# A change to a kernel

A Trainium2 kernel in raw Bass. Each change is traced through the code before it is run; then its result is given, and at the end why.

## The inputs

From the reference program:

~~~python
kernel_name = 'mk_cond_resid_d4_seqx_r4_c012d0'
~~~

The reference program's inputs, by name, type and shape:

~~~text
x: float32 [64, 64, 512]
itok_B_0_15: int32 [64]
itok_B_0_6: int32 [64]
itok_Bx257_0_4111: int32 [64, 257]
itok_B_37_3939: int32 [64]
itok_B_0_7: int32 [64]
fside_8xS_0: float32 [8, 64]
L0_cond_W: float32 [16, 512, 512]
L0_cond_b: float32 [16, 512]
L1_cond_W: float32 [512, 512]
L1_cond_A: float32 [8, 16, 512]
L1_cond_Bm: float32 [8, 512, 16]
L1_cond_scalings: float32 [8]
L2_cond_Wq: float32 [512, 512]
L2_cond_Wk: float32 [256, 512]
L2_cond_Wv: float32 [256, 512]
L2_cond_Wo: float32 [512, 512]
L2_cond_q_norm_scale: float32 [64]
L2_cond_k_norm_scale: float32 [64]
L2_cond_k_blocks: float32 [4112, 4, 16, 64]
L2_cond_v_blocks: float32 [4112, 4, 16, 64]
L3_cond_weights: float32 [8, 64, 64]
~~~

## The kernel

This version passes the check below. Parts that the changes do not touch are left out, as marked.

~~~python
import concourse.bass as bass
from concourse import mybir
from contextlib import ExitStack
F32 = mybir.dt.float32
F32R = mybir.dt.float32r
I32 = mybir.dt.int32
ALU = mybir.AluOpType
ACT = mybir.ActivationFunctionType
AX = mybir.AxisListType
NB, T, D = 64, 64, 512
P = 128
DC = D // P
NP = NB // 2
NE, NA, RANK, NS = 16, 8, 16, 8
H, G, HD = 8, 4, 64
GP = G // 2
BLK, NSLOT, NBLK = 16, 257, 4112
WIN = 256
NK = WIN + T
KVD = 2 * G * HD
WSLOT = (WIN + T) // BLK + 1
WHALF = (WSLOT + 1) // 2
NWIN = 254
RUNS = T // BLK + 1
NRUN = NB * RUNS
REAL_COLS = (0, 12, 12 + RUNS * BLK, 12 + RUNS * BLK + NRUN, 13 + RUNS * BLK + NRUN)
REALS = REAL_COLS[4] + 2 * HD
PREP_STEP = NP - 22
MERGE_PARTS = 4
ROW_STEP = NP - 5
EPS = 1e-6
NONE = 60000
BIG = float(2.0 ** 100)
NEGLEN = WIN + WSLOT * BLK
BITS = 9
PAIR = 2
ROWLEN = NK + 2 ** BITS
KV_SLOTS = 8
KV_AHEAD = 2
KV_EARLY = 4
PACE = 3
PV_INCS = 1
WARM, WARM_X, WARM_T, WARM_Q, WARM_KEYS = 9, 6, 6, 24, 26
OWN = P
BANK = 512
# ... lines 46 to 50 left out
def build(nc, a):
    ctx = ExitStack()
    with ctx:
        def sb(name, shape, dt=F32, scope=ctx):
            return scope.enter_context(nc.sbuf_tensor(name, shape, dt))
        def sem(name):
            return ctx.enter_context(nc.semaphore(name))
        old_pairs = a["kvrows"].rearrange("(q r) n -> q (r n)", r=PAIR)
        new_rows = nc.dram_tensor("new_rows", (NB * T, KVD), F32).ap()
        x2_dram = nc.dram_tensor("x2_dram", (NP, P, D), F32).ap()
        q_dram = nc.dram_tensor("q_dram", (NB, P, GP * P), F32).ap()
        writer = nc.dram_tensor("writer", (NBLK, BLK), I32).ap()
        tok_dram = nc.dram_tensor("tok_dram", (NB, RUNS * BLK), F32).ap()
        blk_dram = nc.dram_tensor("blk_dram", (NB, RUNS), F32).ap()
# ... lines 65 to 93 left out
        cnt = sb("cnt", [P, 3])
        wr_idx = sb("wr_idx", [P, 3], I32)
        table_i = sb("table_i", [P, WHALF, BLK], I32)
        win_both = sb("win_both", [P, WHALF], I32)
        rows = [sb(f"rows{i}", [P, ROWLEN]) for i in range(2)]
        shifted = sb("shifted", [P, ROWLEN])
        bits = sb("bits", [P, BITS])
        none_i = sb("none_i", [P, NBLK * BLK // P], I32)
        ring = sb("ring", [P, KV_SLOTS * 3 * KVD])
        w0 = ring[:, 0:4 * DC * D].rearrange("p (s n) -> p s n", s=4)
        xt = ring[:, XT0:ROT0].rearrange("p (s c t) -> p s c t", s=2, c=DC)
        rot_a, rot_b, rot = (ring[:, ROT0 + 12 * HD * i:ROT0 + 12 * HD * (i + 1)].rearrange("p (g d) -> p g d", d=HD) for i in range(3))
        tab = ring[:, TAB0:CS0].rearrange("p (s w f n) -> p s w f n", s=2, w=2, f=4)
        cs = ring[:, CS0:].rearrange("p (s n) -> p s n", s=2)
        kv = ring[:, :].rearrange("p (s c n) -> p s c n", s=KV_SLOTS, c=3)
        x_in = sb("x_in", [P, 2, D])
        bias_in = sb("bias_in", [P, 2, D])
        xb = x_in
        x1 = sb("x1", [P, 2, D])
        xam = sb("xam", [P, 2, P])
        x2 = sb("x2", [P, 2, D])
        sq = sb("sq", [P, 12, HD])
        ss = sb("ss", [P, 2, 12])
        rms = sb("rms", [P, 2, 12])
        q_rot = sb("q_rot", [P, 2, D])
        kv_out = sb("kv_out", [P, 2, KVD])
        q_t = sb("q_t", [P, 2, 2, DC, T])
        stage = sb("stage", [P, DC * (2 * D + KVD)])
        w1_stage = stage[:, 0:DC * D].rearrange("p (c n) -> p c n", c=DC)
        wqkv_stage = stage[:, DC * D:].rearrange("p (c n) -> p c n", c=DC)
        wo_stage = w1_stage
        tok_row = stage[:, 0:NRUN * BLK].rearrange("p (r o) -> p r o", o=BLK)
        with ExitStack() as first:
            w1_hi, w1_lo = (sb(n, [P, DC, D], F32R, first) for n in ("w1_hi", "w1_lo"))
            wqkv_hi, wqkv_lo = (sb(n, [P, DC, D + KVD], F32R, first) for n in ("wqkv_hi", "wqkv_lo"))
            lora_a = sb("lora_a", [P, DC, P], F32, first)
            lora_b = sb("lora_b", [P, D], F32, first)
            x1t = sb("x1t", [P, DC, P], F32, first)
            x1t_hi, x1t_lo, x2t_hi, x2t_lo = (sb(n, [P, DC, P], F32R, first) for n in ("x1t_hi", "x1t_lo", "x2t_hi", "x2t_lo"))
        q_in = sb("q_in", [P, 4, GP, P])
        wo_hi, wo_lo = (sb(n, [P, DC, D], F32R) for n in ("wo_hi", "wo_lo"))
        kt = sb("kt", [P, 2, GP, T + NK])
        big = sb("big", [P, 2 * 2 * G * NK])
        sm = big[:, 0:2 * G * NK].rearrange("p (s g n) -> p s g n", s=2, g=G)
        prob = big[:, 2 * G * NK:].rearrange("p (s n) -> p s n", s=2)
        mask = sb("mask", [P, 2, T + NK])
        neg_max = sb("neg_max", [P, 2, G])
        row_sum = sb("row_sum", [P, 2, G])
        recip = sb("recip", [P, 2, G])
        pt = sb("pt", [P, 2, 2, 2, P])
        pt2 = sb("pt2", [P, 2, P])
        ot_hi, ot_lo = (sb(n, [P, 2, DC, P], F32R) for n in ("ot_hi", "ot_lo"))
        x2_in, x3, x4 = x_in, bias_in, x1
        bd = sb("bd", [P, 2, P])
        sbias = sb("sbias", [P, 2, 1])
        banks = ctx.enter_context(nc.psum_tensor("banks", [P, 8 * BANK], F32))
        ps = [banks[:, BANK * i:BANK * (i + 1)] for i in range(8)]
        ps_l0, ps_t2, ps_t3, ps_t1, ps_q, ps_kv, ps_la, ps_l1 = ps
        ps_s = [banks[:, n:n + NK] for n in S0]
        ps_kt, ps_pt, ps_pt2, ps_x = ps[3], ps[4:6], ps[6][:, 0:GP * P], ps[7]
        ps_o = ps[6][:, GP * P:2 * GP * P]
        ps_last, ps_mix = ps[0:2], ps[2:4]
        ld_ids, ld_small, ld_ident, ld_la, ld_w1, ld_lb, ld_wq, ld_wkv, ld_late, ld_wo = (sem(n) for n in (
            "ld_ids", "ld_small", "ld_ident", "ld_la", "ld_w1", "ld_lb", "ld_wq", "ld_wkv", "ld_late", "ld_wo"))
        cols_i, win_idx_ready, win_loaded = sem("cols_i"), sem("win_idx_ready"), sem("win_loaded")
        dv = sem("dv")
        pool_set, gains_ready = sem("pool_set"), sem("gains_ready")
        runs_stored, runs_loaded, none_stored = sem("runs_stored"), sem("runs_loaded"), sem("none_stored")
        merged_ready, writer_stored, table_loaded = sem("merged_ready"), sem("writer_stored"), sem("table_loaded")
        rows_ready, idx_t, idx_ready = sem("rows_ready"), sem("idx_t"), sem("idx_ready")
        ld_in = [sem(f"ld_in{i}") for i in range(2)]
        ld_xt = [sem(f"ld_xt{i}") for i in range(2)]
        ld_w0 = [sem(f"ld_w0{i}") for i in range(4)]
        ld_first, ld_rope = sem("ld_first"), sem("ld_rope")
        l0_done, t1_done, la_done, h_done = sem("l0_done"), sem("t1_done"), sem("la_done"), sem("h_done")
        t2_done, qkv_done, t3_done = sem("t2_done"), sem("qkv_done"), sem("t3_done")
        x1_ready, xam_ready, x2_ready = sem("x1_ready"), sem("xam_ready"), sem("x2_ready")
        ss_ready, ab_ready = sem("ss_ready"), sem("ab_ready")
        wo_hi_ready, wo_lo_ready, othi_ready = sem("wo_hi_ready"), sem("wo_lo_ready"), sem("othi_ready")
        w_hi_ready, w1_lo_ready, wqkv_lo_ready = sem("w_hi_ready"), sem("w1_lo_ready"), sem("wqkv_lo_ready")
        x1hi_ready, x1lo_ready, x2hi_ready, x2lo_ready = (sem(n) for n in ("x1hi_ready", "x1lo_ready", "x2hi_ready", "x2lo_ready"))
        x1t_ready, qt_ready, sqv_ready = sem("x1t_ready"), sem("qt_ready"), sem("sqv_ready")
        xb_ready, tab_ready, rms_a, rms_ready = sem("xb_ready"), sem("tab_ready"), sem("rms_a"), sem("rms_ready")
        rot_sum, rot_ready = sem("rot_sum"), sem("rot_ready")
        kv_done, sqk_ready, v_ready, k_last, q_last = (sem(n) for n in ("kv_done", "sqk_ready", "v_ready", "k_last", "q_last"))
        st_x2 = [sem(f"st_x2{i}") for i in range(2)]
        st_kv = [sem(f"st_kv{i}") for i in range(2)]
        st_q = [sem(f"st_q{i}") for i in range(2)]
        ld_q = [sem(f"ld_q{i}") for i in range(4)]
        ld_pair = [sem(f"ld_pair{i}") for i in range(2)]
        g_old = [sem(f"g_old{i}") for i in range(KV_SLOTS)]
        g_new = [sem(f"g_new{i}") for i in range(KV_SLOTS)]
        s_shared, s_done, kt_done, pt_done, pv_done = sem("s_shared"), sem("s_done"), sem("kt_done"), sem("pt_done"), sem("pv_done")
        wo_done, l3_done = sem("wo_done"), sem("l3_done")
        ld_mask = sem("ld_mask")
        mask_ready, sm_ready, recip_ready = sem("mask_ready"), sem("sm_ready"), sem("recip_ready")
        pt0_ready, pt1_ready, pt2_ready, ot_ready = sem("pt0_ready"), sem("pt1_ready"), sem("pt2_ready"), sem("ot_ready")
        x3_ready, x4_ready = sem("x3_ready"), sem("x4_ready")
        e_ready, kt_ready, prob_ready = sem("e_ready"), sem("kt_ready"), sem("prob_ready")
        st_out = [sem(f"st_out{i}") for i in range(2)]
        SMALL_DMAS = 2
        IN_DMAS = 5
        TOK_PARTS = 4
        PAIR_DMAS = 5
        def loop(eng, step, slots, first, end, last):
            for n in range(first):
                step(n, n // slots, n % slots)
            with eng.Fori(first // slots, last // slots) as j:
                for s in range(slots):
                    step(j * slots + s, j, s)
            for n in range(last, end):
                step(n, n // slots, n % slots)
        COLUMN_PARTS, WHOLE = ((0, D // 2), (D // 2, D)), ((0, D),)
        def is_last(pair):
            return isinstance(pair, int) and pair == NP - 1
        def on(n, lag, count):
            return not isinstance(n, int) or 0 <= n - lag < count
        def wait(eng, semaphore, value):
            if not isinstance(value, int) or value > 0:
                eng.wait_ge(semaphore, value)
        waits_passed = {"pool": sem("pool_waits_passed"), "dve": sem("dve_waits_passed")}
        def wait_alone(eng, name, semaphore, value):
            wait(eng, semaphore, value)
            if not isinstance(value, int):
                eng.sem_inc(waits_passed[name], 1)
        block = ctx.enter_context(nc.Block())
        @block.sync
        def _(sp):
# ... lines 222 to 312 left out
            def load_queries(b, s):
                wait(sp, s_done, b * G - 3 * G if not isinstance(b, int) or b >= 4 else 0)
                if isinstance(b, int) and b == NB - 2:
                    sp.wait_ge(st_q[1], NP // 2 * 16)
                sp.dma_start(q_in[:, s, :, :].rearrange("p g m -> p (g m)"),
                             q_dram[bass.ds(b, 1)].rearrange("o p n -> (o p) n")).then_inc(ld_q[s], 16)
# ... lines 319 to 321 left out
                if on(b, -2, NB):
                    load_queries(b + 2, (s + 2) % 4)
                if s % 2 == 0 and on(b, 6, NB):
                    k, t = (b // 2 if isinstance(b, int) else j * 2 + s // 2) - 3, 1 - s // 2
                    for i, (n0, n1) in enumerate(COLUMN_PARTS if is_last(k) else WHOLE):
                        sp.wait_ge(x4_ready, k + 1 + i)
                        sp.dma_start(a["out"][bass.ds(k, 1), :, n0:n1].rearrange("o p d -> (o p) d"), x4[:, t, n0:n1]).then_inc(st_out[t], 16)
                if s % 2 == 0 and on(b, 2, NB):
                    k, t = (b // 2 if isinstance(b, int) else j * 2 + s // 2) - 1, 1 - s // 2
                    wait(sp, x4_ready, k - 1)
                    sp.dma_start(x2_in[:, t, :], x2_dram[bass.ds(k, 1)].rearrange("o p d -> (o p) d")).then_inc(ld_pair[t], 16)
                    for h in range(2):
                        u = sp.value_load(ids_sb[0:1, 1, bass.ds(k * 2 + h, 1)], min_val=0, max_val=NS - 1)
                        sp.dma_start(bd[T * h:T * h + T, t, T * h:T * h + T],
                                     a["w3"][bass.ds(u, 1)].rearrange("o c d -> (o c) d")).then_inc(ld_pair[t], 16)
                        sp.dma_start(sbias[T * h:T * h + T, t, :],
                                     a["b3"][bass.ds(u, 1)].rearrange("o d n -> (o d) n")).then_inc(ld_pair[t], 16)
            loop(sp, phase_two, 4, 8, NB + 6, NB - 4)
            for t in range(2):
                sp.wait_ge(st_out[t], (NP // 2 + (len(COLUMN_PARTS) - 1 if t == (NP - 1) % 2 else 0)) * 16)
                sp.wait_ge(st_kv[t], NP // 2 * 16)
            sp.wait_ge(writer_stored, 48)
            sp.wait_ge(none_stored, 16)
        @block.gpsimd
        def _(pool):
            nc.gpsimd.memset(none_i[:, :], NONE).then_inc(pool_set, 1)
            nc.gpsimd.memset(neg_half[:, :], -0.5).then_inc(pool_set, 1)
            pool.wait_ge(win_idx_ready, 1)
            for w in range(2):
                pool.indirect_dma_start(out=win_i[:, w, :], out_offset=None, in_=a["windows"],
                                        in_offset=bass.IndirectOffsetOnAxis(ap=icol[:, 4 + w:5 + w], axis=0)).then_inc(win_loaded, 16)
            def store_writers():
                pool.wait_ge(none_stored, 16)
                pool.wait_ge(merged_ready, 1)
                for m in range(3):
                    n = P if m < 2 else NB
                    pool.indirect_dma_start(out=writer, out_offset=bass.IndirectOffsetOnAxis(ap=wr_idx[0:n, m:m + 1], axis=0),
                                            in_=merged_i[0:n, m, :], in_offset=None,
                                            bounds_check=NBLK - 1, oob_is_err=False).then_inc(writer_stored, 16)
            def load_writers(w0, w1):
                pool.wait_ge(writer_stored, 48)
                pool.wait_ge(cols_i, 1)
                for w in range(w0, min(w1, WHALF)):
                    pool.indirect_dma_start(out=table_i[:, w, :], out_offset=None, in_=writer,
                                            in_offset=bass.IndirectOffsetOnAxis(ap=win_both[:, w:w + 1], axis=0)).then_inc(
                                                table_loaded, 16)
            def sum_x_bias(k, j, s):
                pool.wait_ge(ld_in[s], IN_DMAS * 16 * (j + 1) - (2 * 16 if isinstance(s, int) and s == 0 else 0))
                nc.gpsimd.tensor_tensor(xb[:, s, :], x_in[:, s, :], bias_in[:, s, :], ALU.add).then_inc(xb_ready, 1)
            SIDE = {PREP_STEP + 3 * MERGE_PARTS: store_writers}
            for n in range(3):
                SIDE[PREP_STEP + 3 * MERGE_PARTS + 1 + n] = lambda n=n: load_writers(4 * n, 4 * n + 4)
            def phase_one(k, j, s):
                if on(k, 2, NP):
                    pool.wait_ge(ss_ready, k - 1)
                    nc.gpsimd.tensor_tensor(rms[:, s, :], ss[:, s, :], neg_half[:, :], ALU.pow).then_inc(rms_ready, 1)
                    pool.wait_ge(ab_ready, k - 1)
                    wait(pool, rot_ready, k - 2)
                    nc.gpsimd.tensor_tensor(rot[:, :, :], rot_a[:, :, :], rot_b[:, :, :], ALU.add).then_inc(rot_sum, 1)
                    pool.wait_ge(rot_sum, k - 1)
                    pool.wait_ge(rms_ready, k - 1)
                    wait(pool, t3_done, k - 3)
                    wait(pool, st_kv[s], 16 * (j - 1))
                    nc.gpsimd.tensor_tensor(q_rot[:, s, :].rearrange("p (g d) -> p g d", d=HD), rot[:, 0:8, :],
                                            rms[:, s, 0:8].unsqueeze(2).to_broadcast([P, 8, HD]), ALU.mult)
                    nc.gpsimd.tensor_tensor(kv_out[:, s, 0:256].rearrange("p (g d) -> p g d", d=HD), rot[:, 8:12, :],
                                            rms[:, s, 8:12].unsqueeze(2).to_broadcast([P, 4, HD]), ALU.mult).then_inc(rot_ready, 1)
                if isinstance(k, int) and k == 2:
# ... lines 390 to 392 left out
                if on(k, 0, NP):
                    wait(pool, ab_ready, k - 1)
                    if isinstance(k, int) and k == 0:
                        pool.wait_ge(ld_rope, 2 * 16)
                    nc.gpsimd.tensor_tensor(tab[:, s, :, :, :].rearrange("p w f n -> p w (f n)"),
                                            gains[:, :, :, :].rearrange("p w f n -> p w (f n)"),
                                            cs[:, s, :].unsqueeze(1).to_broadcast([P, 2, P]), ALU.mult).then_inc(tab_ready, 1)
# ... lines 400 to 403 left out
            def gather_old(b):
                s = b % KV_SLOTS
                if b >= KV_SLOTS:
                    pool.wait_ge(pv_done, PV_INCS * (b - KV_SLOTS + 1))
                if s == ROT0 // (3 * KVD) and b < KV_SLOTS:
                    pool.wait_ge(q_last, 1)
                n = b - KV_AHEAD - PACE + 1
                if n >= 0:
                    pool.wait_ge(s_done, G * n + 2)
                pool.indirect_dma_start(out=kv[:, s, 0:PAIR, :].rearrange("p c n -> p (c n)"), out_offset=None, in_=old_pairs,
                                        in_offset=bass.IndirectOffsetOnAxis(ap=idx[:, b, 0:1], axis=0)).then_inc(g_old[s], 16)
            def gather_first():
                pool.wait_ge(idx_ready, 1)
                pool.wait_ge(l0_done, NP)
                for b in range(KV_EARLY):
                    gather_old(b)
            SIDE[NP - 1] = gather_first
            loop(pool, phase_one, 2, 4, NP + 1, PREP_STEP)
            def last_pow(g0, g1, count):
                t = (NP - 1) % 2
                pool.wait_ge(ss_ready, count)
                nc.gpsimd.tensor_tensor(rms[:, t, g0:g1], ss[:, t, g0:g1], neg_half[:, g0:g1], ALU.pow).then_inc(rms_ready, 1)
            last_pow(8, 12, NP)
            pool.wait_ge(h_done, NP)
            pool.wait_ge(qkv_done, NP)
            nc.gpsimd.memset(bd[:, :, :], 0.0).then_inc(pool_set, 1)
            last_pow(0, 8, NP + 1)
            pool.wait_ge(rot_ready, NP - 1)
            pool.wait_ge(tab_ready, NP)
            def gather_new(b):
# ... lines 434 to 437 left out
                if n > 0:
                    pool.wait_ge(pt_done, 3 * n)
                pool.indirect_dma_start(out=kv[0:OWN, s, 2, :], out_offset=None, in_=new_rows,
                                        in_offset=bass.IndirectOffsetOnAxis(ap=idx[0:OWN, b, 3:4], axis=0)).then_inc(g_new[s], 16)
                pool.wait_ge(g_old[s], 16 * (b // KV_SLOTS + 1))
                for c in range(2):
# ... lines 444 to 447 left out
                    if n >= 0 and c == 1:
                        pool.wait_ge(prob_ready, G * n + 2)
                    pool.indirect_dma_start(out=kv[:, s, c, :], out_offset=None, in_=new_rows,
                                            in_offset=bass.IndirectOffsetOnAxis(ap=idx[:, b, 1 + c:2 + c], axis=0),
                                            bounds_check=NB * T - 1, oob_is_err=False).then_inc(g_new[s], 16)
            for s in range(2):
                pool.wait_ge(st_kv[s], NP // 2 * 16)
            gather_new(0)
            for b in range(1, NB):
                gather_new(b)
                if KV_EARLY <= b + KV_AHEAD < NB:
                    gather_old(b + KV_AHEAD)
        @block.tensor
        def _(pe):
            def keep_warm(count):
                for _ in range(count):
                    nc.tensor.transpose(ps_l0[:, 0:P], ident[:, :], ident[:, :])
            def warm_up(count):
                for _ in range(count):
                    nc.tensor.matmul(ps_l1[:, 0:P], none_i[:, 0:P].bitcast(F32), none_i[:, P:2 * P].bitcast(F32), start=True, stop=True)
            def experts(k, j, s):
                pe.wait_ge(ld_xt[s], 16 * (j + 1))
# ... lines 470 to 477 left out
                for c in range(DC):
# ... lines 479 to 481 left out
                    for h in range(2):
                        last = nc.tensor.matmul(ps_l0[T * h:T * h + T, :], xt[:, s, c, T * h:T * h + T],
                                                w0[:, 2 * s + h, c * D:(c + 1) * D], start=(c == 0), stop=(c == DC - 1))
                last.then_inc(l0_done, 1)
                if isinstance(k, int) and k == 0:
                    warm_up(WARM_X)
            def transpose_x2(k, r):
                pe.wait_ge(x2_ready, k)
                wait(pe, x2lo_ready, k - 1)
                for c in range(DC):
                    last = nc.tensor.transpose(ps_t2[:, c * P:(c + 1) * P], x2[:, r, c * P:(c + 1) * P], ident[:, :])
                last.then_inc(t2_done, 1)
            def project_inputs(k):
                if isinstance(k, int) and k == NP:
# ... lines 496 to 498 left out
                    for ps_out, n0, done in ((ps_kv, D, kv_done), (ps_q, 0, qkv_done)):
                        for x_part, w_part in ((x2t_hi, wqkv_hi), (x2t_hi, wqkv_lo), (x2t_lo, wqkv_hi)):
                            if x_part is x2t_lo:
                                pe.wait_ge(x2lo_ready, k)
                            for c in range(DC):
                                last = nc.tensor.matmul(ps_out[:, :], x_part[:, c, :], w_part[:, c, n0:n0 + D],
                                                        start=(c == 0 and x_part is x2t_hi and w_part is wqkv_hi),
                                                        stop=(c == DC - 1 and x_part is x2t_lo))
                        last.then_inc(done, 1)
                elif on(k, 1, NP):
                    pe.wait_ge(x2hi_ready, k)
# ... lines 510 to 513 left out
                    for ps_out, n0 in ((ps_q, 0), (ps_kv, D)):
                        if isinstance(k, int) and k == 1 and n0 == D:
                            pe.wait_ge(w_hi_ready, 3)
                        for c in range(DC):
                            nc.tensor.matmul(ps_out[:, :], x2t_hi[:, c, :], wqkv_hi[:, c, n0:n0 + D], start=(c == 0), stop=False)
                    pe.wait_ge(x2lo_ready, k)
                    if isinstance(k, int) and k == 1:
                        pe.wait_ge(wqkv_lo_ready, 1)
                    for ps_out, n0 in ((ps_q, 0), (ps_kv, D)):
                        if isinstance(k, int) and k == 1 and n0 == D:
                            pe.wait_ge(wqkv_lo_ready, 2)
                        for c in range(DC):
                            nc.tensor.matmul(ps_out[:, :], x2t_lo[:, c, :], wqkv_hi[:, c, n0:n0 + D], start=False, stop=False)
                        for c in range(DC):
                            last = nc.tensor.matmul(ps_out[:, :], x2t_hi[:, c, :], wqkv_lo[:, c, n0:n0 + D], start=False, stop=(c == DC - 1))
                    last.then_inc(qkv_done, 1)
            def transpose_queries(k, s):
                if isinstance(k, int) and k == NP + 1:
                    pe.wait_ge(q_last, 1)
                else:
                    pe.wait_ge(rot_ready, k - 1)
                wait(pe, qt_ready, k - 2)
                for c in range(DC):
                    last = nc.tensor.transpose(ps_t3[:, c * P:(c + 1) * P], q_rot[:, s, c * P:(c + 1) * P], ident[:, :])
                last.then_inc(t3_done, 1)
            def phase_one(k, j, s):
                r = 1 - s
# ... lines 541 to 549 left out
                if isinstance(k, int) and k == NP - 1:
                    pe.wait_ge(rows_ready, 1)
                    pe.wait_ge(xam_ready, NP - 1)
                    for c in range(2):
                        nc.tensor.transpose(ps_la[:, (1 + c) * P:(2 + c) * P], rows[0][:, c:WIN:PAIR], ident[:, :])
                    nc.tensor.transpose(ps_la[:, P + WIN:], rows[0][:, WIN:WIN + P], ident[:, :]).then_inc(idx_t, 1)
                if on(k, 2, NP) and not (isinstance(k, int) and k == NP):
                    transpose_queries(k, s)
                if on(k, 0, NP):
# ... lines 559 to 562 left out
                    for c in range(DC):
                        last = nc.tensor.transpose(ps_t1[:, c * P:(c + 1) * P], x1[:, s, c * P:(c + 1) * P], ident[:, :])
                    last.then_inc(t1_done, 1)
                    if isinstance(k, int) and k == 0:
                        warm_up(WARM_T)
# ... lines 568 to 573 left out
                if on(k, 0, NP):
# ... lines 575 to 580 left out
                    for c in range(DC):
                        last = nc.tensor.matmul(ps_la[:, 0:P], lora_a[:, c, :], x1t[:, c, :], start=(c == 0), stop=(c == DC - 1))
                    last.then_inc(la_done, 1)
                    wait(pe, x2_ready, k)
                    if isinstance(k, int) and k == 0:
# ... lines 586 to 589 left out
                    for x_part, w_part in ((x1t_hi, w1_hi), (x1t_hi, w1_lo), (x1t_lo, w1_hi)):
                        for c in range(DC):
                            nc.tensor.matmul(ps_l1[:, :], x_part[:, c, :], w_part[:, c, :],
                                             start=(c == 0 and x_part is x1t_hi and w_part is w1_hi), stop=False)
                    pe.wait_ge(xam_ready, k + 1)
                    if isinstance(k, int) and k == 0:
                        pe.wait_ge(ld_lb, 16)
                    nc.tensor.matmul(ps_l1[:, :], xam[:, s, :], lora_b[:, :], start=False, stop=True).then_inc(h_done, 1)
            loop(pe, phase_one, 2, 4, NP + 2, NP - 2)
            pe.wait_ge(idx_ready, 1)
# ... lines 600 to 604 left out
            def transpose_keys(b, j, s, p):
                if p == 0:
                    pe.wait_ge(g_old[s], 16 * (j + 1))
                    pe.wait_ge(g_new[s], 48 * (j + 1))
                wait(pe, kt_ready, 2 * b + p)
                for c in range(2):
                    nc.tensor.transpose(ps_kt[:, T + c * P:T + (c + 1) * P], kv[:, s, c, p * P:(p + 1) * P], ident[:, :])
                last = nc.tensor.transpose(own_kt, kv[:, s, 2, p * P:(p + 1) * P], ident[:, :])
                last.then_inc(kt_done, 1)
            keep_warm(WARM_KEYS)
            for p in range(GP):
                transpose_keys(0, 0, 0, p)
            def phase_two(b, j, s):
# ... lines 618 to 621 left out
                def scores():
# ... lines 623 to 625 left out
                    def piece(g, n0, n1):
                        r0, k0 = HD * (g % 2), T * (1 - g % 2)
                        return nc.tensor.matmul(banks[:, S0[g] + n0:S0[g] + n1], q_in[r0:r0 + HD, s % 4, g // 2, :],
                                                kt[r0:r0 + HD, s % 2, g // 2, k0 + n0:k0 + n1], start=True, stop=True)
                    piece(2, BANK - NK, NK).then_inc(s_shared, 1)
                    piece(1, 0, NK).then_inc(s_done, 1)
# ... lines 632 to 636 left out
                def transpose_probs():
                    for p, copied in ((0, pt0_ready), (1, pt1_ready)):
                        pe.wait_ge(prob_ready, G * b - G + 2 * p + 2)
                        wait(pe, copied, b - 1)
                        for q in range(2):
                            for c in range(2):
                                last = nc.tensor.transpose(ps_pt[p][:, (q * 2 + c) * P:(q * 2 + c + 1) * P],
                                                           prob[:, r % 2, (5 * p + 3 * q + c) * P:(5 * p + 3 * q + c + 1) * P], ident[:, :])
                        last.then_inc(pt_done, 1)
                    wait(pe, pt2_ready, b - 1)
                    wait(pe, ot_ready, b - 1)
                    for p in range(GP):
                        last = nc.tensor.transpose(ps_pt2[:, p * P:(p + 1) * P], prob[:, r % 2, (5 * p + 2) * P:(5 * p + 3) * P], ident[:, :])
                    last.then_inc(pt_done, 1)
                def values():
                    pe.wait_ge(pt0_ready, b)
                    pe.wait_ge(pt1_ready, b)
                    pe.wait_ge(pt2_ready, b)
                    wait(pe, ot_ready, b - 1)
                    for p in range(GP):
                        for c in range(2):
                            for q in range(2):
                                v0 = G * HD + (2 * p + q) * HD
                                nc.tensor.matmul(ps_o[HD * q:HD * q + HD, p * P:(p + 1) * P], kv[:, r, c, v0:v0 + HD], pt[:, p, q, c, :],
                                                 start=(c == 0 and p == 0), stop=False, skip_group_check=True)
                    for p in range(GP):
                        for q in range(2):
                            v0 = G * HD + (2 * p + q) * HD
                            last = nc.tensor.matmul(ps_o[HD * q:HD * q + HD, p * P:(p + 1) * P], kv[T * q:T * q + T, r, 2, v0:v0 + HD],
                                                    pt2[T * q:T * q + T, p, :], start=False, stop=(p == GP - 1), skip_group_check=True)
                    last.then_inc(pv_done, 1)
                def project(chunks, out, n0=0, n1=D):
                    for c in chunks:
                        for n, (o_part, w_part) in enumerate(((ot_hi, wo_hi), (ot_hi, wo_lo), (ot_lo, wo_hi))):
                            last = nc.tensor.matmul(out[:, n0:n1], o_part[:, pair_s, c, :], w_part[:, c, n0:n1],
                                                    start=(c == 0 and n == 0), stop=(c == DC - 1 and n == 2))
                    return last
                if on(b, 0, NB):
                    scores()
                behind_probs = isinstance(b, int) and b == NB
                if second_half and not behind_probs and not is_last(pair):
                    project(range(DC // 2, DC), ps_x).then_inc(wo_done, 1)
                if on(b, -1, NB):
                    transpose_keys(b + 1, j + (s == KV_SLOTS - 1), (s + 1) % KV_SLOTS, 0)
                if on(b, 1, NB):
                    transpose_probs()
                if second_half and behind_probs:
                    project(range(DC // 2, DC), ps_x).then_inc(wo_done, 1)
                if on(b, -1, NB):
                    transpose_keys(b + 1, j + (s == KV_SLOTS - 1), (s + 1) % KV_SLOTS, 1)
                if first_half:
                    pe.wait_ge(ot_ready, 2 * pair + 2)
                    if isinstance(b, int) and b == 3:
                        pe.wait_ge(wo_hi_ready, 1)
                        pe.wait_ge(wo_lo_ready, DC)
                    if is_last(pair):
                        for i, (n0, n1) in enumerate(COLUMN_PARTS):
                            project(range(DC), ps_last[i], n0, n1).then_inc(wo_done, 1)
                    else:
                        wait(pe, x4_ready, pair)
# ... lines 697 to 699 left out
                if second_half:
                    pe.wait_ge(ld_pair[pair_s], PAIR_DMAS * 16 * (j * 2 + s // 4))
                    for i, (n0, n1) in enumerate(COLUMN_PARTS if is_last(pair) else WHOLE):
                        pe.wait_ge(x3_ready, pair + 1 + i)
                        nc.tensor.matmul((ps_mix[i] if is_last(pair) else ps_x)[:, n0:n1], bd[:, pair_s, :], x3[:, pair_s, n0:n1],
                                         start=True, stop=True).then_inc(l3_done, 1)
                if on(b, 1, NB) and not behind_probs:
                    values()
            loop(pe, phase_two, KV_SLOTS, KV_SLOTS, NB + 3, NB - KV_SLOTS)
        @block.scalar
        def _(act):
            act.dma_start(numbers[:, :], a["numbers"]).then_inc(ld_small, 16)
            act.dma_start(reals[:, :], a["reals"]).then_inc(ld_small, 16)
            act.wait_ge(ld_w1, 16)
            nc.scalar.activation(w1_hi[:, :, :], w1_stage, ACT.Copy).then_inc(w_hi_ready, 1)
            def copy_queries(k, j, s):
                act.wait_ge(t3_done, k - 1)
                wait(act, st_q[s], 16 * j - 16)
                nc.scalar.activation(q_t[:, s, :, :, :], ps_t3[:, :].rearrange("p (c h t) -> p h c t", c=DC, h=2),
                                     ACT.Copy).then_inc(qt_ready, 1)
            def store_queries(k, s):
                act.wait_ge(qt_ready, k - 1)
                act.dma_start(q_dram[bass.ds(k * 2 - 4, 2)].rearrange("h p n -> p h n"),
                              q_t[:, s, :, :, :].rearrange("p h c t -> p h (c t)")).then_inc(st_q[s], 16)
            def phase_one(k, j, s):
                r = 1 - s
                if on(k, 1, NP):
                    act.wait_ge(t2_done, k)
                    wait(act, qkv_done, k - 1)
                    nc.scalar.activation(x2t_hi[:, :, :].rearrange("p c t -> p (c t)"), ps_t2[:, :], ACT.Copy).then_inc(x2hi_ready, 1)
                if on(k, 2, NP) and not (isinstance(k, int) and k == NP):
                    copy_queries(k, j, s)
                if on(k, 0, NP):
                    act.wait_ge(t1_done, k + 1)
                    wait(act, h_done, k)
                    nc.scalar.activation(x1t_hi[:, :, :].rearrange("p c t -> p (c t)"), ps_t1[:, :], ACT.Copy).then_inc(x1hi_ready, 1)
                    nc.scalar.activation(x1t[:, :, :].rearrange("p c t -> p (c t)"), ps_t1[:, :], ACT.Copy).then_inc(x1t_ready, 1)
                if isinstance(k, int) and k == 0:
                    act.wait_ge(ld_wq, 16)
                    nc.scalar.activation(wqkv_hi[:, :, 0:D], wqkv_stage[:, :, 0:D], ACT.Copy).then_inc(w_hi_ready, 1)
                if isinstance(k, int) and k == 0:
                    act.wait_ge(ld_wkv, 2 * 16)
                    nc.scalar.activation(wqkv_hi[:, :, D:], wqkv_stage[:, :, D:], ACT.Copy).then_inc(w_hi_ready, 1)
                if on(k, 2, NP) and not (isinstance(k, int) and k == NP):
                    store_queries(k, s)
                if isinstance(k, int) and k == NP:
# ... lines 746 to 748 left out
                    act.wait_ge(st_kv[r], 16 * (j - 1 + s))
                    nc.scalar.activation(kv_out[:, r, 256:512], ps_kv[:, 256:512], ACT.Copy).then_inc(v_ready, 1)
                    act.wait_ge(qkv_done, k)
                    nc.scalar.activation(sq[:, 0:8, :].rearrange("p g d -> p (g d)"), ps_q[:, :], ACT.Square).then_inc(sqv_ready, 1)
                    copy_queries(k, j, s)
                    store_queries(k, s)
                elif on(k, 1, NP):
                    act.wait_ge(qkv_done, k)
                    wait(act, ss_ready, k - 1)
                    nc.scalar.activation(sq[:, 0:8, :].rearrange("p g d -> p (g d)"), ps_q[:, :], ACT.Square)
                    nc.scalar.activation(sq[:, 8:12, :].rearrange("p g d -> p (g d)"), ps_kv[:, 0:256], ACT.Square)
                    wait(act, st_kv[r], 16 * (j - 1 + s))
                    nc.scalar.activation(kv_out[:, r, 256:512], ps_kv[:, 256:512], ACT.Copy).then_inc(sqv_ready, 1)
            loop(act, phase_one, 2, 4, NP + 1, NP)
            act.wait_ge(ld_wo, 16)
            act.wait_ge(h_done, NP)
            act.wait_ge(qkv_done, NP)
            nc.scalar.activation(wo_hi[:, :, :], wo_stage, ACT.Copy).then_inc(wo_hi_ready, 1)
            phase_one(NP + 1, (NP + 1) // 2, (NP + 1) % 2)
            def copy_keys(b, s, p):
                act.wait_ge(kt_done, 2 * b + p + 1)
                wait(act, s_done, G * b - G if not isinstance(b, int) or b >= 2 else 0)
                nc.scalar.activation(kt[:, s % 2, p, :], ps_kt[:, 0:T + NK], ACT.Copy).then_inc(kt_ready, 1)
            for p in range(GP):
                copy_keys(0, 0, p)
            def phase_two(b, j, s):
                def exps(g):
                    act.wait_ge(sm_ready, G * b + g + 1)
                    wait(act, pt_done, 3 * b - 3)
                    nc.scalar.activation(prob[:, s % 2, g * NK:(g + 1) * NK], sm[:, s % 2, g, :], ACT.Exp, bias=neg_max[:, s % 2, g:g + 1],
                                         scale=-1.0, accum_out=row_sum[:, s % 2, g:g + 1]).then_inc(e_ready, 1)
                def copy_second():
                    act.wait_ge(pt_done, 3 * b - 1)
                    wait(act, pv_done, b - 1)
                    nc.scalar.activation(pt[:, 1, :, :, :].rearrange("p q c t -> p (q c t)"), ps_pt[1][:, :], ACT.Copy).then_inc(pt1_ready, 1)
                def copy_own():
                    act.wait_ge(pt_done, 3 * b)
                    nc.scalar.activation(pt2[:, :, :].rearrange("p q t -> p (q t)"), ps_pt2[:, 0:GP * P], ACT.Copy).then_inc(pt2_ready, 1)
                keys_lead = s % 2 == 1
                if keys_lead and on(b, -1, NB):
                    copy_keys(b + 1, s + 1, 0)
                if on(b, 0, NB):
                    exps(0)
                    exps(1)
                if not keys_lead and on(b, -1, NB):
                    copy_keys(b + 1, s + 1, 0)
                if on(b, 1, NB):
                    copy_second()
                    copy_own()
                if on(b, 0, NB):
                    exps(2)
                    exps(3)
                if on(b, -1, NB):
                    copy_keys(b + 1, s + 1, 1)
                if on(b, 1, NB):
                    pair = (b - 1) // 2 if isinstance(b, int) else j * 2 + (s - 1) // 2
                    h = (s - 1) % 2
                    act.wait_ge(pv_done, b)
                    wait(act, wo_done, pair - 1)
                    nc.scalar.activation(ot_hi[:, ((s - 1) % 4) // 2, :, T * h:T * h + T],
                                         ps_o[:, 0:2 * P].rearrange("p (c t) -> p c t", c=2 * GP), ACT.Copy).then_inc(othi_ready, 1)
            loop(act, phase_two, 4, 4, NB + 1, NB - 4)
        @block.vector
        def _(dve):
            chain = [0]
            def link(ins):
                chain[0] += 1
                ins.then_inc(dv, 1)
                dve.wait_ge(dv, chain[0])
            V = nc.vector
# ... lines 819 to 852 left out
            def take_tables():
                dve.wait_ge(win_loaded, 32)
                link(V.tensor_copy(win_f[:, :, :], win_i[:, :, :]))
                link(V.tensor_copy(win_both[NB:P, :], win_i[NB:P, 0, 0:WHALF]))
                link(V.tensor_copy(win_both[0:NB, 0:WSLOT - WHALF], win_i[0:NB, 0, WHALF:]))
                link(V.tensor_copy(win_both[0:NB, WSLOT - WHALF:], win_i[0:NB, 0, WSLOT - 1:]))
                V.tensor_copy(scol[:, 5:6], scol[:, 3:4]).then_inc(cols_i, 1)
                for m in range(3):
                    for h in range(2 if m < 2 else 1):
                        link(V.tensor_copy(run_col[T * h:T * h + T, m:m + 1], win_f[T * h:T * h + T, 1, 2 * m + h:2 * m + h + 1]))
            def merge_runs(m, part):
                n = P if m < 2 else NB
                if part == 0:
                    dve.wait_ge(runs_loaded, (1 + TOK_PARTS) * 16)
                    count_later(m, n)
                for o in range(BLK * part // MERGE_PARTS, BLK * (part + 1) // MERGE_PARTS):
                    link(V.tensor_tensor_reduce(later[0:n, :], same[0:n, m, :], tok_row[0:n, :, o], 1.0, 0.0, ALU.mult, ALU.max,
                                                accum_out=merged[0:n, m, o:o + 1]))
                if part == MERGE_PARTS - 1:
                    name_writers(m, n)
            def count_later(m, n):
                link(V.tensor_scalar(same[0:n, m, :], blk_row[0:n, :], run_col[0:n, m:m + 1], None, ALU.is_equal))
                link(V.scalar_tensor_tensor(later[0:n, :], run_row[0:n, :], fcols[0:n, R0 + m:R0 + m + 1], same[0:n, m, :],
                                            ALU.is_gt, ALU.mult, accum_out=cnt[0:n, m:m + 1]))
            def name_writers(m, n):
                link(V.scalar_tensor_tensor(wr_idx[0:n, m:m + 1], cnt[0:n, m:m + 1], 8192.0, run_col[0:n, m:m + 1], ALU.mult, ALU.add))
                link(V.tensor_scalar(merged2[0:n, m, :], merged[0:n, m, :], 0.0, NONE + 1.0, ALU.is_equal, ALU.mult))
                link(V.scalar_tensor_tensor(merged_i[0:n, m, :], merged[0:n, m, :], -1.0, merged2[0:n, m, :], ALU.add, ALU.add))
                if m == 2:
                    V.tensor_copy(scol[:, 6:7], scol[:, 3:4]).then_inc(merged_ready, 1)
            def make_rows():
                link(V.memset(rows[0][:, NEGLEN:], 0.0))
                link(V.tensor_scalar(win_f[:, 0, :], win_f[:, 0, :], float(BLK), None, ALU.mult))
                link(V.tensor_tensor(rows[0][0:NB, WIN:NEGLEN].rearrange("p (w o) -> p w o", o=BLK),
                                     win_f[0:NB, 0, :].unsqueeze(2).to_broadcast([NB, WSLOT, BLK]),
                                     mrow[0:NB, 0:BLK].unsqueeze(1).to_broadcast([NB, WSLOT, BLK]), ALU.add))
                dve.wait_ge(table_loaded, 16 * WHALF)
                link(V.tensor_copy(rows[0][NB:P, WIN:WIN + WHALF * BLK], table_i[NB:P, :, :].rearrange("p w o -> p (w o)")))
                link(V.tensor_copy(rows[0][NB:P, WIN + WHALF * BLK:NEGLEN],
                                   table_i[0:NB, 0:WSLOT - WHALF, :].rearrange("p w o -> p (w o)")))
                link(V.tensor_copy(rows[0][:, 0:WIN], rows[0][:, WIN:WIN + 1].to_broadcast([P, WIN])))
            def shift_rows(part):
                for i in range(3 * part, min(3 * part + 3, BITS - 1)):
                    n = BITS - 1 - i
                    size = NK + 2 ** n - 1
                    src, dst = rows[i % 2], rows[(i + 1) % 2]
                    link(V.tensor_tensor(shifted[:, 0:size], src[:, 2 ** n:2 ** n + size], src[:, 0:size], ALU.subtract))
                    link(V.scalar_tensor_tensor(dst[:, 0:size], shifted[:, 0:size], bits[:, n:n + 1], src[:, 0:size], ALU.mult, ALU.add))
                if part == 2:
                    link(V.tensor_tensor(shifted[:, 0:T], rows[0][:, WIN - 1:NK - 1], rows[0][:, WIN:NK], ALU.subtract))
                    link(V.scalar_tensor_tensor(rows[0][:, NK:NK + T], shifted[:, 0:T], bits[:, 0:1], rows[0][:, WIN:NK], ALU.mult, ALU.add))
                    V.tensor_copy(rows[0][:, WIN:NK], rows[0][:, NK:NK + T]).then_inc(rows_ready, 1)
            def take_indices():
                dve.wait_ge(idx_t, 1)
                tview = ps_la[:, P:].rearrange("p (c w b) -> p c w b", c=3, w=2)
                V.tensor_scalar(idx[:, :, 0], tview[:, 0, 0, :], 1.0 / PAIR, None, ALU.mult)
                for c in range(PAIR):
                    V.tensor_copy(idx[:, :, 1 + c], tview[:, c, 1, :])
                V.tensor_copy(idx[:, :, 3], tview[:, 2, 1, :]).then_inc(idx_ready, 1)
# ... lines 912 to 936 left out
            SIDE = {2: take_tables, ROW_STEP: make_rows, NP - 1: take_indices}
# ... lines 938 to 942 left out
            def add_x1(k, s):
                dve.wait_ge(l0_done, k + 1)
                dve.wait_ge(xb_ready, k + 1)
                wait(dve, t1_done, k - 1)
                wait(dve, x2_ready, k - 1)
                V.tensor_tensor(x1[:, s, :], ps_l0[:, :], xb[:, s, :], ALU.add).then_inc(x1_ready, 1)
            def split_x2(k):
                dve.wait_ge(x2hi_ready, k)
                V.tensor_tensor(x2t_lo[:, :, :].rearrange("p c t -> p (c t)"), ps_t2[:, :],
                                x2t_hi[:, :, :].rearrange("p c t -> p (c t)").bitcast(F32), ALU.subtract).then_inc(x2lo_ready, 1)
            def split_inputs(i):
                dve.wait_ge(w_hi_ready, 2 + i)
                V.tensor_tensor(wqkv_lo[:, :, D * i:D * i + D], wqkv_stage[:, :, D * i:D * i + D],
                                wqkv_hi[:, :, D * i:D * i + D].bitcast(F32), ALU.subtract).then_inc(wqkv_lo_ready, 1)
            def phase_one(k, j, s):
# ... lines 958 to 982 left out
                elif on(k, 1, NP):
# ... lines 984 to 990 left out
                    for w, src, g0, n in ((0, ps_q, 0, 8), (1, ps_kv, 8, 4)):
# ... lines 992 to 995 left out
                        V.tensor_tensor(rot_b[:, g0:g0 + n, 0:32], u[:, :, 32:64], t[:, 2, :].unsqueeze(1).to_broadcast([P, n, 32]), ALU.mult)
                        last = V.tensor_tensor(rot_b[:, g0:g0 + n, 32:64], u[:, :, 0:32], t[:, 3, :].unsqueeze(1).to_broadcast([P, n, 32]),
                                               ALU.mult)
                    last.then_inc(ab_ready, 1)
                if on(k, 0, NP):
                    dve.wait_ge(h_done, k + 1)
# ... lines 1002 to 1005 left out
            def make_mask(b, s):
                wait(dve, sm_ready, G * b - G)
                V.tensor_copy(mask[:, s % 2, NK - 1:NK], beyond[:, bass.ds(b, 1)])
                V.tensor_scalar(mask[:, s % 2, T:NK - 1], iota[:, 0:WIN - 1], first_key[:, bass.ds(b, 1)], BIG,
                                ALU.is_lt, ALU.mult).then_inc(mask_ready, 1)
# ... lines 1011 to 1013 left out
            def phase_two(b, j, s):
                def copy_first():
                    dve.wait_ge(pt_done, 3 * b - 2)
                    wait(dve, pv_done, b - 1)
                    V.tensor_copy(pt[:, 0, :, :, :].rearrange("p q c t -> p (q c t)"), ps_pt[0][:, :]).then_inc(pt0_ready, 1)
                def split_outputs():
                    dve.wait_ge(othi_ready, b)
                    h, t = (s - 1) % 2, ((s - 1) % 4) // 2
                    V.tensor_tensor(ot_lo[:, t, :, T * h:T * h + T], ps_o[:, 0:2 * P].rearrange("p (c t) -> p c t", c=2 * GP),
                                    ot_hi[:, t, :, T * h:T * h + T].bitcast(F32), ALU.subtract).then_inc(ot_ready, 1)
                added, finished = s % 2 == 0 and on(b, 4, NB), s % 2 == 1 and on(b, 5, NB)
                pair, pair_s = (b // 2 if isinstance(b, int) else j * 2 + s // 2) - 2, s // 2
                def masked(g):
                    dve.wait_ge(s_done, G * b + G)
                    wait_alone(dve, "dve", e_ready, G * b + g - 2 * G + 1)
                    k0 = T * (1 - g % 2)
                    V.tensor_tensor_reduce(sm[:, s % 2, g, :], ps_s[g], mask[:, s % 2, k0:k0 + NK], 1.0, 3.0e38,
                                           ALU.add, ALU.min, accum_out=neg_max[:, s % 2, g:g + 1]).then_inc(sm_ready, 1)
                if finished:
                    wait(dve, st_out[pair_s], 16 * (j - 1))
                    for i, (n0, n1) in enumerate(COLUMN_PARTS if is_last(pair) else WHOLE):
                        dve.wait_ge(l3_done, pair + 1 + i)
                        dve.wait_ge(x3_ready, pair + 1 + i)
                        V.scalar_tensor_tensor(x4[:, pair_s, n0:n1], (ps_mix[i] if is_last(pair) else ps_x)[:, n0:n1], sbias[:, pair_s, 0:1],
# ... lines 1038 to 1046 left out
                if added:
                    dve.wait_ge(ld_pair[pair_s], PAIR_DMAS * 16 * j)
                    for i, (n0, n1) in enumerate(COLUMN_PARTS if is_last(pair) else WHOLE):
                        dve.wait_ge(wo_done, pair + 1 + i)
                        V.tensor_tensor(x3[:, pair_s, n0:n1], (ps_last[i] if is_last(pair) else ps_x)[:, n0:n1], x2_in[:, pair_s, n0:n1],
                                        ALU.add).then_inc(x3_ready, 1)
# ... lines 1053 to 1075 left out
def kernel(x, itok_B_0_15, itok_B_0_6, itok_Bx257_0_4111, itok_B_37_3939, itok_B_0_7, fside_8xS_0, L0_cond_W, L0_cond_b,
# ... lines 1077 to 1081 left out
    A = np.ascontiguousarray
# ... lines 1083 to 1087 left out
    windows = np.lib.stride_tricks.sliding_window_view(padded, WSLOT, axis=1)
    wq = np.asarray(L2_cond_Wq).reshape(GP, 2, 2, HD, DC, P).transpose(5, 4, 0, 2, 1, 3)
    wo = np.asarray(L2_cond_Wo).reshape(D, GP, 2, 2, HD).transpose(2, 4, 1, 3, 0)
    kvrows = np.concatenate([np.asarray(t).transpose(0, 2, 1, 3).reshape(NBLK * BLK, G * HD)
# ... lines 1092 to 1123 left out
    arrays.update({
# ... lines 1125 to 1131 left out
        "numbers": A(np.concatenate([np.tile(kvl, 2)[:, None], np.broadcast_to(kvl, (P, NB)),
# ... lines 1133 to 1139 left out
    aps = {n: nc.dram_tensor("in_" + n, v.shape, mybir.dt.from_np(v.dtype), kind="ExternalInput").ap() for n, v in arrays.items()}
    aps["out"] = nc.dram_tensor("out", (NP, P, D), F32, kind="ExternalOutput").ap()
# ... lines 1142 to 1145 left out
~~~

## The check

Each version is built for the chip and then run in the instruction-level simulator with its race detector on. The run must end, and the outputs must be finite and agree with the reference within bounds. A version can fail by a data race, a semaphore race, a deadlock, NaN or inf, wrong values, a read of memory that it has not written, or a refusal by the build. The simulator fills memory that was never written with NaN and refuses most reads of bytes that still belong to an earlier tile.

## Change 1, to the kernel above

~~~diff
--- before.py
+++ after.py
@@ -141,7 +141,7 @@
         row_sum = sb("row_sum", [P, 2, G])
         recip = sb("recip", [P, 2, G])
         pt = sb("pt", [P, 2, 2, 2, P])
-        pt2 = sb("pt2", [P, 2, P])
+        pt2 = sb("pt2", [P, 2, GP, P])
         ot_hi, ot_lo = (sb(n, [P, 2, DC, P], F32R) for n in ("ot_hi", "ot_lo"))
         x2_in, x3, x4 = x_in, bias_in, x1
         bd = sb("bd", [P, 2, P])
@@ -184,7 +184,7 @@
         g_old = [sem(f"g_old{i}") for i in range(KV_SLOTS)]
         g_new = [sem(f"g_new{i}") for i in range(KV_SLOTS)]
         s_shared, s_done, kt_done, pt_done, pv_done = sem("s_shared"), sem("s_done"), sem("kt_done"), sem("pt_done"), sem("pv_done")
-        wo_done, l3_done = sem("wo_done"), sem("l3_done")
+        wo_done, l3_done, pt2_set = sem("wo_done"), sem("l3_done"), sem("pt2_set")
         ld_mask = sem("ld_mask")
         mask_ready, sm_ready, recip_ready = sem("mask_ready"), sem("sm_ready"), sem("recip_ready")
         pt0_ready, pt1_ready, pt2_ready, ot_ready = sem("pt0_ready"), sem("pt1_ready"), sem("pt2_ready"), sem("ot_ready")
@@ -346,6 +346,7 @@
         def _(pool):
             nc.gpsimd.memset(none_i[:, :], NONE).then_inc(pool_set, 1)
             nc.gpsimd.memset(neg_half[:, :], -0.5).then_inc(pool_set, 1)
+            nc.gpsimd.memset(pt2[:, :, :, :], 0.0).then_inc(pt2_set, 1)
             pool.wait_ge(win_idx_ready, 1)
             for w in range(2):
                 pool.indirect_dma_start(out=win_i[:, w, :], out_offset=None, in_=a["windows"],
@@ -662,8 +663,8 @@
                     for p in range(GP):
                         for q in range(2):
                             v0 = G * HD + (2 * p + q) * HD
-                            last = nc.tensor.matmul(ps_o[HD * q:HD * q + HD, p * P:(p + 1) * P], kv[T * q:T * q + T, r, 2, v0:v0 + HD],
-                                                    pt2[T * q:T * q + T, p, :], start=False, stop=(p == GP - 1), skip_group_check=True)
+                            last = nc.tensor.matmul(ps_o[HD * q:HD * q + HD, p * P:(p + 1) * P], kv[:, r, 2, v0:v0 + HD],
+                                                    pt2[:, q, p, :], start=False, stop=(p == GP - 1), skip_group_check=True)
                     last.then_inc(pv_done, 1)
                 def project(chunks, out, n0=0, n1=D):
                     for c in chunks:
@@ -782,8 +783,13 @@
                     wait(act, pv_done, b - 1)
                     nc.scalar.activation(pt[:, 1, :, :, :].rearrange("p q c t -> p (q c t)"), ps_pt[1][:, :], ACT.Copy).then_inc(pt1_ready, 1)
                 def copy_own():
+                    if isinstance(b, int) and b == 1:
+                        act.wait_ge(pt2_set, 1)
                     act.wait_ge(pt_done, 3 * b)
-                    nc.scalar.activation(pt2[:, :, :].rearrange("p q t -> p (q t)"), ps_pt2[:, 0:GP * P], ACT.Copy).then_inc(pt2_ready, 1)
+                    for q in range(2):
+                        last = nc.scalar.activation(pt2[T * q:T * q + T, q, :, :].rearrange("p g t -> p (g t)"), ps_pt2[T * q:T * q + T, 0:GP * P],
+                                                    ACT.Copy)
+                    last.then_inc(pt2_ready, 1)
                 keys_lead = s % 2 == 1
                 if keys_lead and on(b, -1, NB):
                     copy_keys(b + 1, s + 1, 0)
~~~

### Trace

**Step 1. The diff, hunk by hunk.**
- `pt2` grows from `[P, 2, P]` to `[P, 2, GP, P]`: 1024 to 2048 bytes per partition. The first free index is now q, the second the group pair p.
- A new semaphore `pt2_set`.
- Pool gets `memset(pt2[:, :, :, :], 0.0)` with `pt2_set` +1, third in its queue.
- `values()`: the own-key matmuls contract over 128 partitions of `kv[:, r, 2, ...]` and `pt2[:, q, p, :]`, instead of 64. The output is still `ps_o` in bank 6.
- `copy_own`: a wait on `pt2_set` at b == 1, then two ScalarE copies, each on 64 partitions. The second carries `pt2_ready`.

**Step 2. Legality of the operands.**
The stationary operand is `[128, 64]`, the moving one `[128, 128]`, and the output starts at partition 0 or 64. Both inputs start at partition 0 and have K = 128. The copies go from `ps_pt2[64q:64q+64, 0:256]` to `pt2[64q:64q+64, q, :, :]`, 256 elements on each side, starting at partition 0 or 64. The memset is in SBUF, where Pool may write. Nothing here is refused.

**Step 3. Is the new arithmetic right if the zeros stand?**
The old product used partitions 64q to 64q+63 of both operands. The new one adds the other 64 partitions, where `pt2[other half, q, ...]` should be 0. `kv[:, r, 2, :]` is gathered in full, as `kv[0:OWN, s, 2, :]` with OWN = 128. `transpose_keys` has waited for `g_new` at 48 per round. So the sum is equal, provided the off-half blocks are zero when read. The blocks at stake are `pt2[64:128, 0]` and `pt2[0:64, 1]`. `copy_own` writes neither; only the memset does.

**Step 4. PSUM flags and ordering in bank 6.**
The start flags are in the first loop and unchanged. The own matmuls still use `start=False`, on the same columns and quadrants, so they accumulate. The two copies read bank 6 after `pt_done >= 3*b`, and PE writes `ps_o` there only after `pt2_ready >= b`. That increment is on the second copy. ScalarE's queue is strict FIFO, and the increment comes after both reads.

**Step 5. Can copy_own overwrite pt2 under the preceding values()?**
At b = 2, `copy_second` runs earlier on ScalarE and waits for `pv_done >= 1`, which follows the last own matmul of b = 1. The same holds at b = 33 (32) and b = 64 (63). Closed. `pt2_ready` still rises once per batch.

**Step 6. Does the pt2_set wait always run?**
`loop(act, phase_two, 4, 4, NB + 1, NB - 4)` unrolls n = 0 to 3 with Python integers, so b == 1 is traced and waits for 1. The memset depends on nothing, so there is no deadlock.

**Step 7. Who owns the bytes of pt2 when the memset runs?**
`w1_hi` to `x2t_lo` are entered in `with ExitStack() as first`, which closes before `q_in` is allocated. Leaving the context deallocates them, so later tensors take the same bytes. Offsets from the start of that region, per partition:
- first: `w1_hi` 0, `w1_lo` 8192, `wqkv_hi` 16384, `wqkv_lo` 32768, `lora_a` 49152, `lora_b` 51200, `x1t` 53248, `x1t_hi` 55296, `x1t_lo` 57344, `x2t_hi` 59392, `x2t_lo` 61440, end 63488.
- later: `q_in` 0 (4096 B), `wo_hi` 4096, `wo_lo` 12288, `kt` 20480 (2·2·384·4 = 6144), `big` 26624 (20480), `mask` 47104 (3072), three statistics of 32 B from 50176, `pt` 50272 (4096), `pt2` 54368 to 56416.

So `pt2` lies over the tail of `x1t` and the head of `x1t_hi`. Small padding would move this by some bytes, not out of a region that runs to 63488. ScalarE's waits for `h_done` and `qkv_done` at NP before it writes `wo_hi` match this reuse.

**Step 8. Do the zeros survive phase one?**
ScalarE's `phase_one` writes both tensors in full for every k from 0 to 31: `activation(x1t_hi[...], ps_t1[:, :], ACT.Copy)` and `activation(x1t[...], ps_t1[:, :], ACT.Copy)`, all 128 partitions by 512 columns.
- `pt2[64:128, 0]`, bytes 54368 to 55392, is `x1t` elements 280 to 511 and `x1t_hi` elements 0 to 23.
- `pt2[0:64, 1]`, bytes 55392 to 56416, is `x1t_hi` elements 24 to 279.

After k = 31 both blocks hold the last pair's transposed `x1`. The memset ran before k = 0 and is never repeated. The only later printed writes to `pt2` are the diagonal blocks. At b = 1 the own matmuls multiply `kv[64:128, r, 2, ...]` by `x1t` leftovers for q = 0, and `kv[0:64, r, 2, ...]` by `x1t_hi` leftovers for q = 1. The same garbage enters every batch up to the last.

**Step 9. Is the early memset also a race with ScalarE's x1t writes?**
`sum_x_bias` is later in Pool's queue and raises `xb_ready`. `add_x1` on VectorE waits for it and raises `x1_ready`. The transposes of `x1` raise `t1_done`, and ScalarE waits `t1_done >= k + 1`. PE's wait before those transposes is left out, as is the call of the first `sum_x_bias`. Each Q7 core serves its own partitions in queue order, and an instruction completes only when all eight have finished, so `xb_ready` implies that the memset has landed. The printed lines give an ordered overwrite, not a race. After that, ScalarE's own order and `pt2_ready` put the leftovers before PE's read.

**Step 10. Never-written memory or NaN?**
The bytes were written, by the memset and then by ScalarE under the name `x1t` or `x1t_hi`. They are finite. Whether a raw tensor's bytes count as an earlier tile's cannot be read from these lines; the address was explicitly handed over and written by defined instructions, so finite stale data is the likelier outcome.

**Step 11. The shift of later tensors.**
`ot_hi` moves to 56416, `ot_lo` to 60512, `bd` to 64608. The first two are written after phase one. `bd`'s memset follows `h_done` and `qkv_done` at NP. Growth is 1 KiB; the full total cannot be formed because allocations are left out.

**Step 12. Weighing.**
Operands, waits and accumulation hold. The certain fault is that the zero blocks are set while phase one still owns the bytes, and are overwritten 32 times before `values()` reads them. The attention outputs should gain a term of unnormalised `x1` values times the other half's rows of `kv[:, r, 2, ...]`, far above rounding. Wrong finite values are forecast. A refusal over another tensor's leftovers comes second, a race report on the early memset third.

Verdict before the run: it gives wrong values (chance of passing: 4 in 100).

### Result

The version read memory that it had not written, or went out of bounds.

~~~text
RuntimeError: Attempt to read data for sbuf tensor pt2 (id: 75) accessed memory that's potentially conflicting with
  - x1t (line 55, 
~~~

## Trying a fix

Step 8 found this fault. The message, cut after "line 55,", names a read of `pt2` (id 75) conflicting with `x1t`. The zeroing of `pt2` must follow phase one's last use of those bytes, beside the `bd` memset, behind `h_done` and `qkv_done` at NP.

~~~diff
--- before.py
+++ after.py
@@ -347,5 +347,4 @@
             nc.gpsimd.memset(none_i[:, :], NONE).then_inc(pool_set, 1)
             nc.gpsimd.memset(neg_half[:, :], -0.5).then_inc(pool_set, 1)
-            nc.gpsimd.memset(pt2[:, :, :, :], 0.0).then_inc(pt2_set, 1)
             pool.wait_ge(win_idx_ready, 1)
             for w in range(2):
@@ -429,4 +428,5 @@
             pool.wait_ge(qkv_done, NP)
             nc.gpsimd.memset(bd[:, :, :], 0.0).then_inc(pool_set, 1)
+            nc.gpsimd.memset(pt2[:, :, :, :], 0.0).then_inc(pt2_set, 1)
             last_pow(0, 8, NP + 1)
             pool.wait_ge(rot_ready, NP - 1)
~~~

The last matmul behind `h_done` follows every use of `x1t` and `x1t_hi`, so the memset takes the bytes once they are free and nothing later overwrites the zero blocks. `copy_own` waits for `pt2_set`, and `pt2_ready` carries that order to PE. Pool needs nothing from attention before the memset, so no deadlock is expected, and allocation is unchanged. The remaining risk is a second fault in left-out lines, which is small. Chance of passing: 92 in 100.

The patched version passed the check.

The run confirms that zeroing `pt2` behind `h_done` and `qkv_done` at NP cures the fault; the patched version was not run on a chip. That every use of `x1t_hi` precedes the last `h_done` rests partly on left-out lines, such as the write of `x1t_lo`. By the same waits, the place after `last_pow(0, 8, NP + 1)` should serve too; it was not run.

## Why change 1 failed

The rule that decides the case is in the stated check: most reads of bytes that still belong to an earlier tile are refused, the own-key matmuls' read of `pt2` among them. Leaving the scope of `first` frees the addresses, but only a write under the new name takes the bytes over. Before the change `copy_own` wrote the whole of `pt2` in each batch, ahead of the own-key matmuls, so no byte was read under another owner.

A chip would be harmed too, by the code alone: the matmul would add products of leftover `x1` values and the other half's rows of `kv[:, r, 2, ...]`. Not run.

The trace in hindsight. Steps 7 and 8 found the overlap and the overwritten zeros. Step 10 went wrong: it called finite stale data "the likelier outcome" and said that ownership "cannot be read from these lines". The check's own text states the refusal, and Step 8 had shown that the off-half blocks were last written under the old names. Step 10 assumed that leaving the scope hands the bytes over. The read comes before any output can be compared, so the refusal comes before wrong values could be found. Step 12 and the verdict carried the error on: they forecast wrong finite values and put the refusal, which is what happened, second.

Step 9 closed the early-memset race on the printed lines, yet Step 12 still listed it as a third possibility. In the patched version the memset is no longer early, so that question falls away. The offsets of Step 7 recount correctly, with padding not printed.

To carry over. When a buffer in reused scope memory is cleared once and later written only in part, check that the clear comes after the old owner's last use, read or write. If the old owner writes the bytes after the clear, this simulator refuses most reads of the uncovered part, a matmul's as here among them, before any value is compared, and a chip would read the leftovers.
